# A change to a kernel

A Trainium2 kernel in raw Bass for eight cores. Each change is traced through the code before it is run; then its result is given, and at the end why.

## The inputs

The reference program's inputs, by name, type and shape, before any split over the cores:

~~~text
L0_attn_x: float32 [8, 2048, 2048]
L0_attn_Wq: float32 [2048, 2048]
L0_attn_Wk: float32 [2048, 2048]
L0_attn_Wv: float32 [2048, 2048]
L0_attn_Wg: float32 [2048, 16]
L0_attn_bg: float32 [16]
L0_attn_Wo: float32 [2048, 2048]
L0_attn_bo: float32 [2048]
L0_ffn_wq_gate: int32 [5632, 2048]
L0_ffn_s_gate: float32 [5632]
L0_ffn_wq_up: int32 [5632, 2048]
L0_ffn_s_up: float32 [5632]
L0_ffn_wq_down: int32 [2048, 5632]
L0_ffn_s_down: float32 [2048]
~~~

## The kernel

This version passes the check below. Parts that the changes do not touch are left out, as marked.

~~~python
import contextlib
import numpy as np
import concourse.bass as bass
import concourse.mybir as mybir
from concourse.bass_utils import run_bass_kernel_spmd
F32 = mybir.dt.float32
BF16 = mybir.dt.bfloat16
I32 = mybir.dt.int32
F16 = mybir.dt.float16
AF = mybir.ActivationFunctionType
ALU = mybir.AluOpType
E_LO = float(np.float64(0.0005) / 0.9995)
# ... lines 13 to 15 left out
L, DM, FH, H = 2048, 2048, 5632, 16
NC = L // 128
KT = DM // 128
HG, NG = 4, 4
SEQ = [(g, b * 4 + i) for b in range(4) for g in (0, 1) for i in range(4)]
SEQ += [(g, c) for g in (2, 3) for c in range(NC)]
NU = len(SEQ)
# ... lines 23 to 39 stand in the diff
        return nc.dram_tensor(name, shape, dt, kind=kind).ap()
    x_h = ext("x", [L, DM], F32)
    xT_h = ext("xT", [DM, L], F32)
    w_h = {p: ext("w" + p, [NG, 128, KT * 512], F32) for p in "qkv"}
    wg_h = ext("wg", [128, KT * H], F32)
# ... lines 45 to 51 stand in the diff
    sd_h = ext("sd", [128, DT], F32)
    rope_h = ext("rope", [L, 128], F32)
# ... lines 54 to 60 stand in the diff
    t1k, t2k, t1q, t2q = [at(n, 128, 512, F32, BASE + 81920 + i * 2048) for i, n in
                          enumerate(("t1k", "t2k", "t1q", "t2q"))]
    xnT = at("xnT", 128, KT * L, F16, R1)
    xb = [at("xb0", 128, DM, F32, YT + 8192), at("xb1", 128, DM, F32, W_SLOT[5])]
    xnb = at("xnb", 128, DM, F16, BASE + 90112)
    ys = [at(f"ys{i}", 128, HG * 512, BF16, YT + i * 4096) for i in range(4)]
    yto = [at(f"yto{i}", 128, HG * L, BF16, W_SLOT[i]) for i in range(3)]
    cur = [WB]
    def work(name, parts, cols, dt, nbytes):
        t = at(name, parts, cols, dt, cur[0])
        cur[0] += (nbytes + 15) // 16 * 16
        assert cur[0] <= 229344, name
        return t
# ... lines 74 to 87 left out
    rope = [work(f"rope{i}", 128, 128, F32, 512) for i in range(2)]
    lnp = [work(f"lnp{i}", 128, 4, F32, 16) for i in range(2)]
    dens = work("dens", 128, HG, F32, 16)
    rden = work("rden", 128, HG, F32, 16)
    bg_sb = work("bg_sb", H, 1, F32, 4)
    nbg = work("nbg", H, 1, F32, 4)
# ... lines 94 to 99 stand in the diff
    bscr = at("bscr", 16, 128, F32, cur[0])
    sg_sb = work("sg_sb", 128, FKT, F32, FKT * 4)
    su_sb = work("su_sb", 128, FKT, F32, FKT * 4)
    sd_sb = work("sd_sb", 128, DT, F32, DT * 4)
    bo_sb = work("bo_sb", 128, DT, F32, DT * 4)
# ... lines 105 to 119 stand in the diff
        return cnt(u, (NC - 1,))
    def n_smul(u):
        return cnt(u, (0, NC - 1))
    def before(u):
        kept = [i for i in range(u) if SEQ[i][0] % 2 == SEQ[u][0] % 2 and SEQ[i][1] < NC - 1]
# ... lines 125 to 135 left out
    with contextlib.ExitStack() as st:
        def sem(name):
            return st.enter_context(nc.semaphore(name))
        def sems(name, n):
            return [sem(f"{name}{i}") for i in range(n)]
        pb = [st.enter_context(nc.psum_tensor(f"pb{i}", [128, 512], F32)) for i in range(8)]
        pbh = [p[:].bitcast(BF16) for p in pb]
        pbx = [p[:].bitcast(F16) for p in pb]
        iota_done, eps_ve, const_ve, nbg_ve = sem("iota_done"), sem("eps_ve"), sem("const_ve"), sem("nbg_ve")
        small_in, bg_in, wg_in = sem("small_in"), sem("bg_in"), sem("wg_in")
        x_in, rope_in = sems("x_in", 2), sems("rope_in", 2)
        w_in = [sems(f"w_in{i}h", 2) for i in range(6)]
        ln_ve, std_act, xn_act, xt_mm, xnT_act = sem("ln_ve"), sem("std_act"), sem("xn_act"), sem("xt_mm"), sem("xnT_act")
        logit_mm, adec_mm, dec_ve, dec_exp = sem("logit_mm"), sem("adec_mm"), sem("dec_ve"), sem("dec_exp")
        k_mm, q_mm, v_mm = sem("k_mm"), sem("q_mm"), sem("v_mm")
        k_rot, q_rot = sem("k_rot"), sem("q_rot")
        k_add, q_add = sem("k_add"), sem("q_add")
        k_elu, q_elu = sem("k_elu"), sem("q_elu")
        k_fin, q_fin, v_fin = sem("k_fin"), sem("q_fin"), sem("v_fin")
        qkT_mm, qkT_act = sem("qkT_mm"), sem("qkT_act")
        score_mm, masked = sem("score_mm"), sem("masked")
        numer_mm, state_mm = sem("numer_mm"), sem("state_mm")
        den_ve, y_ve, s_add, s_mul, sb_act = sem("den_ve"), sem("y_ve"), sem("s_add"), sem("s_mul"), sem("sb_act")
# ... lines 159 to 171 stand in the diff
            return t[:].rearrange("p (h x j) -> p h x j", h=HG, x=2)
        def yT_cols(k, tb):
            g, a = k // HG, k % HG * 512
            if g == NG - 1:
                return ys[tb][:, a:a + 512]
            return yto[g][:, tb * 2048 + a:tb * 2048 + a + 512]
# ... lines 178 to 186 stand in the diff
                def weights(slot, p, g):
                    for hf in range(2):
                        c0 = hf * 8 * 512
                        e.dma_start(wsl[slot][:, c0:c0 + 4096], w_h[p][g, :, c0:c0 + 4096]
                                    ).then_inc(w_in[slot][hf], 16)
# ... lines 192 to 198 left out
                for w in range(NU + 2):
# ... lines 200 to 203 left out
                    if u >= 0 and SEQ[u][1] not in (0, NC - 1):
# ... lines 205 to 208 left out
                        e.tensor_tensor(s3, s3, aC[:, a0:a0 + HG][:, :, None].broadcast_to([128, HG, 129]),
                                        ALU.mult).then_inc(s_mul, 1)
                    if w < NU:
                        e.wait_ge(k_rot, w + 1)
                        e.tensor_tensor(t1k[:], t1k[:], t2k[:], ALU.add).then_inc(k_add, 1)
                        e.wait_ge(q_rot, w + 1)
                        e.tensor_tensor(t1q[:], t1q[:], t2q[:], ALU.add).then_inc(q_add, 1)
# ... lines 216 to 219 left out
                    if w in (27, 31):
# ... lines 221 to 225 left out
                        e.wait_ge(v_mm, w + 1)
                        weights(o + 2, "v", 2 + o // 3)
                    if w == 50:
                        e.wait_ge(xt_mm, 2 * NC)
                        e.dma_start(wob[0][:], wo_h[0, :, :]).then_inc(wo_in[0], 16)
                    if w == NU:
                        e.wait_ge(k_mm, NU)
# ... lines 233 to 252 stand in the diff
                    if t in (2, 3):
                        e.wait_ge(xn_act, t - 1)
                    elif t >= 4:
# ... lines 256 to 272 left out
                for w in range(NU + 2):
# ... lines 274 to 279 left out
                    if u >= 0 and SEQ[u][0] < NG - 1 and SEQ[u][1] % 4 == 3:
                        g, c = SEQ[u]
                        b, _ = block(u)
                        e.wait_ge(yT_act, u + 1)
                        e.dma_start(yt_sp[g, c // 4, :, :], ys[b][:]).then_inc(yt_out[b], 16)
                    if w == 40:
# ... lines 286 to 291 stand in the diff
                        for g in range(NG - 1):
                            e.wait_ge((k_mm, q_mm, v_mm)[g], 3 * NC)
                            e.dma_start(yto[g][:].rearrange("p (b f) -> p b f", b=4),
                                        yt_sp[g, :, :, :].rearrange("b p f -> p b f")).then_inc(yt_in[g], 16)
# ... lines 296 to 339 stand in the diff
                    slot = g % 2 * 3 + i
                    if u:
                        e.wait_ge((k_rot, q_rot, v_fin)[i], u)
                    for k in range(KT):
                        if c == 0 and k % 8 == 0:
                            e.wait_ge(w_in[slot][k // 8], 16 * (g // 2 + 1))
                        mm = e.matmul(pb[i][:], xcols(k, c), wsl[slot][:, k * 512:(k + 1) * 512],
                                      start=(k == 0), stop=(k == KT - 1))
                    mm.then_inc((k_mm, q_mm, v_mm)[i], 1)
                def logits(t, w):
# ... lines 350 to 353 left out
                    e.wait_ge(xnT_act, 2 * (t + 1))
                    for k in range(KT):
                        mm = e.matmul(pb[4][0:H, 0:128], wgb[:, k * H:(k + 1) * H], xcols(k, t),
                                      start=(k == 0), stop=(k == KT - 1))
                    mm.then_inc(logit_mm, 1)
                def decays(t, w):
                    if w >= 2:
                        e.wait_ge(yT_act, w - 1)
# ... lines 362 to 365 left out
                def transpose_x(t, w):
# ... lines 367 to 369 left out
                    if t:
                        e.wait_ge(xnT_act, 2 * t)
# ... lines 372 to 374 left out
                    for hf in range(2):
                        for k in range(8 * hf, 8 * hf + 8):
                            mm = e.transpose(pbx[6 - hf][:, (k % 8) * 128:(k % 8 + 1) * 128],
                                             xnb[:, k * 128:(k + 1) * 128], identx[:])
                        mm.then_inc(xt_mm, 1)
                def transpose_qk(u):
# ... lines 381 to 387 left out
                    for h in range(HG):
                        mm = e.transpose(pbh[3][:, h * 128:(h + 1) * 128], qb[:, h * 128:(h + 1) * 128], ident[:])
                    mm.then_inc(qkT_mm, 1)
                def transpose_y(u):
                    e.wait_ge(y_ve, u + 1)
                    for h in range(HG):
                        mm = e.transpose(pbh[7][:, h * 128:(h + 1) * 128], yb[:, h * 128:(h + 1) * 128], ident[:])
                    mm.then_inc(yT_mm, 1)
                def scores(u, gates):
# ... lines 397 to 401 left out
                    for h in range(HG):
                        mm = e.matmul(pb[4][:, h * 128:(h + 1) * 128],
                                      qkT[:, 512 + h * 128:512 + (h + 1) * 128],
                                      qkT[:, h * 128:(h + 1) * 128], start=True, stop=True)
                    mm.then_inc(score_mm, 1)
                def recur(u, w):
# ... lines 408 to 410 left out
                    if u:
                        e.wait_ge(yT_act, u)
                        e.wait_ge(y_ve, u)
                    for t in at_step(w):
                        e.wait_ge(xnT_act, 2 * (t + 1))
# ... lines 416 to 425 left out
                    for h in range(HG):
# ... lines 427 to 435 left out
                        mm = e.matmul(pb[5][:, h * 128:(h + 1) * 128], a, vb[u % 2][:, h * 128:(h + 1) * 128],
                                      start=(c == 0), stop=True)
                    mm.then_inc(numer_mm, 1)
                    if c == NC - 1:
                        return
                    for h in range(HG):
                        mm = e.matmul(pb[6][:, h * 128:(h + 1) * 128], kb[u % 2][:, h * 128:(h + 1) * 128],
                                      vb[u % 2][:, h * 128:(h + 1) * 128], start=True, stop=True)
                    mm.then_inc(state_mm, 1)
                def out_proj(dt, tb, k0, k1):
                    if k0 == 0:
# ... lines 447 to 452 left out
                        if dt >= 2:
                            e.wait_ge(wo_act, dt * 4 + tb - 7)
                        if dt == 0:
                            if tb == 0:
                                e.wait_ge(k_rot, NU)
                            if tb == 1:
                                e.wait_ge(q_rot, NU)
                            if tb == 3:
                                e.wait_ge(v_fin, NU)
                    for k in range(k0, k1):
                        mm = e.matmul(wo_bank(dt, tb)[:], wob[dt % 4][:, k * 128:(k + 1) * 128], yT_cols(k, tb),
                                      start=(k == 0), stop=(k == KT - 1))
                    if k1 == KT:
                        mm.then_inc(wo_mm, 1)
                for w in range(-1, NU + 2):
                    if 0 <= w < NU:
                        if SEQ[w][0] == 0:
                            e.wait_ge(xnT_act, 2 * (SEQ[w][1] + 1))
# ... lines 471 to 494 left out
                    if w == NU:
                        out_proj(0, 3, 0, 12)
                e.wait_ge(yT_act, NU)
                for tb in range(4):
                    out_proj(0, tb, 12, KT)
# ... lines 500 to 544 stand in the diff
                    b, n = x_buf(t)
                    e.wait_ge(x_in[b], 16 * n)
                    for i in range(4):
# ... lines 548 to 553 left out
                def scale_shift(t):
# ... lines 555 to 560 left out
                    e.tensor_scalar(out=p[:, 1:2], in0=mv[:, 0:1], scalar1=-1.0, scalar2=p[:, 0:1],
                                    op0=ALU.mult, op1=ALU.mult).then_inc(ln_ve, 1)
# ... lines 563 to 572 left out
                def decay_out(t):
                    cs = slice(t * H, (t + 1) * H)
                    e.wait_ge(adec_mm, t + 1)
                    e.tensor_copy(ainv[:, cs], pb[7][:, 400:416]).then_inc(dec_ve, 1)
                    e.tensor_copy(ainv_b[:, cs], pb[7][:, 400:416]).then_inc(dec_ve, 1)
                    e.reciprocal(aC[:, cs], pb[7][:, 416:432]).then_inc(dec_ve, 1)
                def rotate(u, b, t1, t2, rot, mm, fin):
# ... lines 580 to 582 left out
                    e.wait_ge(mm, u + 1)
# ... lines 584 to 590 left out
                    e.tensor_tensor(halves(t2)[:, :, 1, :], p4[:, :, 0, :],
                                    sn[:, None, :].broadcast_to([128, HG, 64]), ALU.mult).then_inc(rot, 1)
                def final_k(u):
# ... lines 594 to 597 left out
                    e.scalar_tensor_tensor(out=kb[u % 2][:], in0=t2k[:], scalar=1.0, in1=t1k[:],
                                           op0=ALU.min, op1=ALU.add).then_inc(k_fin, 1)
                def final_q(u):
# ... lines 601 to 603 left out
                    e.scalar_tensor_tensor(out=qb[:], in0=t2q[:], scalar=1.0, in1=t1q[:],
                                           op0=ALU.min, op1=ALU.add).then_inc(q_fin, 1)
                def final_v(u):
                    g, c = SEQ[u]
                    a0 = c * H + g * HG
                    e.wait_ge(v_mm, u + 1)
# ... lines 610 to 616 left out
                def mask_scores(u):
# ... lines 618 to 621 left out
                    e.tensor_tensor(heads(Am), heads(pb[4]), mask[:, None, :].broadcast_to([128, HG, 128]),
                                    ALU.mult).then_inc(masked, 1)
                def outputs(u):
# ... lines 625 to 627 left out
                    e.scalar_tensor_tensor(out=dens[:], in0=ainv[:, a0:a0 + HG], scalar=ATT_EPS,
                                           in1=pb[7][:, 256:260], op0=ALU.mult, op1=ALU.add).then_inc(den_ve, 1)
# ... lines 630 to 643 left out
                    e.tensor_tensor(heads(yb), heads(pb[5]), rden[:, :, None].broadcast_to([128, HG, 128]),
                                    ALU.mult).then_inc(y_ve, 1)
# ... lines 646 to 648 left out
                    if c == 0:
                        e.tensor_tensor(s3[:, :, 0:128], heads(pb[6]), ac.broadcast_to([128, HG, 128]), ALU.mult
                                        ).then_inc(s_add, 1)
                    else:
# ... lines 653 to 658 stand in the diff
                e.tensor_scalar(out=ident16[:], in0=t1k[0:16, 0:16], scalar1=0.0, scalar2=None, op0=ALU.is_equal)
                e.tensor_scalar(out=mask[:], in0=t1k[:, 0:128], scalar1=-0.5, scalar2=None, op0=ALU.is_gt
                                ).then_inc(const_ve, 1)
# ... lines 662 to 665 left out
                for w in range(-2, NU + 2):
# ... lines 667 to 680 left out
                    if 0 <= w < NU:
                        final_k(w)
                    for t in at_step(w + 1):
                        stats(t)
# ... lines 685 to 734 stand in the diff
                    g, c = SEQ[u]
                    if c:
                        e.wait_ge(s_mul, n_smul(u))
# ... lines 738 to 740 left out
                    e.activation(S_b[g % 2][:], S_f[g % 2][:], AF.Copy).then_inc(sb_act, 1)
                def qk_out(u):
# ... lines 743 to 745 left out
                    e.activation(qkT[:], pbh[3], AF.Copy).then_inc(qkT_act, 1)
                def y_out_(u):
# ... lines 748 to 752 left out
                    e.activation(ys[b][:].rearrange("p (h t) -> p h t", h=HG)[:, :, c % 4 * 128:(c % 4 + 1) * 128],
                                 pbh[7][:, 0:512].rearrange("p (h t) -> p h t", h=HG), AF.Copy
                                 ).then_inc(yT_act, 1)
                def deviation(t):
                    if t == 0:
                        e.wait_ge(eps_ve, 1)
                    e.wait_ge(ln_ve, 7 * t + 5)
                    e.activation(lnp[t % 2][:, 2:3], mv[:, 1:2], AF.Sqrt, bias=lneps[:]).then_inc(std_act, 1)
                def normalise(t):
# ... lines 762 to 764 left out
                    e.activation(xnb[:], xb[x_buf(t)[0]][:], AF.Identity, bias=lnp[t % 2][:, 1:2],
                                 scale=lnp[t % 2][:, 0:1]).then_inc(xn_act, 1)
# ... lines 767 to 795 left out
                e.wait_ge(small_in, 64)
                for dt in range(DT):
                    for tb in range(4):
                        e.wait_ge(wo_mm, dt * 4 + tb + 1)
                        if dt >= 2 and tb == 0:
# ... lines 801 to 819 stand in the diff
    t = np.arange(n, dtype=np.float32)
    freqs = (t[:, None] * inv[None, :]).astype(np.float32)
    cos = np.cos(freqs.astype(np.float64)).astype(np.float32)
    sin = np.sin(freqs.astype(np.float64)).astype(np.float32)
    return np.concatenate([cos, sin], axis=1)
def make_in_maps(x_full, wq, wk, wv, wg, bg, wo, bo, wqg, sg, wqu, su, wqd, sd):
    def f32(a):
        return np.ascontiguousarray(np.asarray(a, np.float32))
    def proj(w):
        return f32(np.asarray(w, np.float32).reshape(KT, 128, NG, 512).transpose(2, 1, 0, 3)
                   ).reshape(NG, 128, KT * 512)
    def stationary(w, nb, kb):
# ... lines 832 to 845 stand in the diff
    return [dict(base, x=f32(x_full[b]), xT=f32(x_full[b].T)) for b in range(x_full.shape[0])]
def kernel(L0_attn_x, L0_attn_Wq, L0_attn_Wk, L0_attn_Wv, L0_attn_Wg, L0_attn_bg,
           L0_attn_Wo, L0_attn_bo, L0_ffn_wq_gate, L0_ffn_s_gate, L0_ffn_wq_up,
           L0_ffn_s_up, L0_ffn_wq_down, L0_ffn_s_down):
    x = np.asarray(L0_attn_x, dtype=np.float32)
# ... lines 851 to 856 left out
~~~

## The check

Each version is built for the chip and then run in the instruction-level simulator with its race detector on. The run must end, and the outputs must be finite and agree with the reference within bounds. A version can fail by a data race, a semaphore race, a deadlock, NaN or inf, wrong values, a read of memory that it has not written, or a refusal by the build. The simulator fills memory that was never written with NaN and refuses most reads of bytes that still belong to an earlier tile.

## Change 1, to the kernel above

~~~diff
--- before.py
+++ after.py
@@ -23,17 +23,21 @@
 T_STEP = [t - 1 if t < 4 else 2 * t - 4 for t in range(NC)]
 DEC = 6
 FKT = FH // 128
-NSP = 21
+NB = FKT
+LH = L // 2
 DT = DM // 128
 BASE = 16512
 R1 = BASE + 94208
 R2 = BASE + 159744
-R3 = BASE + 180224
-R4 = BASE + 202752
+R4 = BASE + 204800
 R5 = BASE + 210944
 WB = BASE + 192512
 W_SLOT = [BASE + i * 16384 for i in range(5)] + [R2]
 YT = BASE + 176128
+RAW = [R2, R2 + 8192, BASE + 184320]
+SUMS = [BASE + 192512, BASE + 198656]
+GSET = [BASE + 151552, BASE + 176128]
+ORDER = (1, 2, 6, 7, 5, 4, 3)
 def build_program():
     nc = bass.Bass("TRN2", target_bir_lowering=False)
     def ext(name, shape, dt, kind="ExternalInput"):
@@ -45,7 +49,7 @@
     bg_h = ext("bg", [H, 1], F32)
     wo_h = ext("wo", [DT, 128, KT * 128], F32)
     bo_h = ext("bo", [128, DT], F32)
-    wgu_h = ext("wgu", [FKT, 128, 2 * KT * 128], I32)
+    wgu_h = ext("wgu", [NB, 128, 4096], I32)
     sg_h = ext("sg", [128, FKT], F32)
     su_h = ext("su", [128, FKT], F32)
     wd_h = ext("wd", [DT, 128, FKT * 128], I32)
@@ -54,7 +58,7 @@
     yT_h = ext("yT", [DM, L], F32, "ExternalOutput")
     yt_sp = ext("yt_sp", [NG - 1, 4, 128, HG * 512], BF16, "Internal")
     s_sp = ext("s_sp", [DT, 128, L], F32, "Internal")
-    gu_sp = ext("gu_sp", [NSP, 128, L], BF16, "Internal")
+    xn_sp = ext("xn_sp", [128, KT * LH], F16, "Internal")
     def at(name, parts, cols, dt, offset):
         return nc.alloc_sbuf_tensor_at(name, [parts, cols], dt, offset=offset, align_bytes=16)
     wsl = [at(f"wsl{i}", 128, KT * 512, BF16, o) for i, o in enumerate(W_SLOT)]
@@ -94,6 +98,7 @@
     bnst = work("bnst", 128, 24, F32, 96)
     mv = work("mv", 128, 2, F32, 8)
     lneps = work("lneps", 128, 1, F32, 4)
+    nzero = work("nzero", 128, 1, F32, 4)
     ident16 = work("ident16", 16, 16, F32, 64)
     wgb = work("wgb", 128, KT * H, BF16, KT * H * 2)
     cur[0] = max(cur[0], R5)
@@ -105,15 +110,16 @@
     wob = [at(f"wob{i}", 128, KT * 128, BF16, o) for i, o in
            enumerate([BASE + 90112] + [W_SLOT[3] + i * 4096 for i in range(3)])]
     sst = [at(f"sst{i}", 128, L, F32, W_SLOT[4] + i * 8192) for i in range(2)]
-    wgu = [at(f"wgu{i}", 128, 2 * KT * 128, F16, R2 + i * 8192) for i in range(2)]
-    stag = at("stag", 128, L, BF16, R2 + 16384)
-    gub = at("gub", 128, (FKT - NSP) * L, BF16, BASE)
-    gul = at("gul", 128, NSP * L, BF16, R1)
-    wdb = [at(f"wdb{i}", 128, FKT * 128, BF16, R3 + i * 11264) for i in range(2)]
-    gs = [at(f"gs{i}", 128, 512, F32, R4 + i * 2048) for i in range(2)]
-    ein_s = at("ein_s", 128, 512, F32, R4)
-    ein_x = at("ein_x", 128, 512, F32, R4 + 2048)
-    eg = [at(f"eg{i}", 128, 512, F32, R4 + 4096 + i * 2048) for i in range(2)]
+    xr = xnT[:, 0:KT * LH]
+    xt = at("xt", 128, 3 * 4096, F16, R1 + 32768)
+    raw = [at(f"raw{i}", 128, 4096, F16, o) for i, o in enumerate(RAW)]
+    wsum = [at(f"wsum{i}", 128, 3072, F16, o) for i, o in enumerate(SUMS)]
+    gset = [[at(f"gset{i}{j}", 128, 512, F32, o + j * 2048) for j in range(4)] for i, o in enumerate(GSET)]
+    gu = at("gu", 128, FKT * LH, BF16, BASE)
+    wdb = [at("wdb0", 128, FKT * 128, BF16, RAW[2]), at("wdb1", 128, FKT * 128, BF16, RAW[0])]
+    ein_s = [at(f"ein_s{i}", 128, 512, F32, GSET[0] + i * 2048) for i in range(2)]
+    ein_x = [at(f"ein_x{i}", 128, 512, F32, GSET[0] + 4096 + i * 2048) for i in range(2)]
+    eg = [at(f"eg{i}", 128, 512, F32, GSET[1] + i * 2048) for i in range(4)]
     def cnt(u, skip):
         return sum(1 for g, c in SEQ[:u + 1] if c not in skip)
     def n_state(u):
@@ -159,13 +165,17 @@
         yT_mm, yT_act = sem("yT_mm"), sem("yT_act")
         yt_out, yt_in = sems("yt_out", 2), sems("yt_in", 3)
         wo_in, wo_mm, wo_act, s_out = sems("wo_in", 4), sem("wo_mm"), sem("wo_act"), sems("s_out", 2)
-        gu_w, gu_sub = sems("gu_w", 2), sem("gu_sub")
-        gate_mm, up_mm, gate_act, gu_ve = sem("gate_mm"), sem("up_mm"), sem("gate_act"), sem("gu_ve")
-        spill = sems("spill", 4)
-        gu_in = sems("gu_in", 7)
-        wd_in, wd_sub = sems("wd_in", 2), sem("wd_sub")
+        xn_out, xr_in, xt_ve = sem("xn_out"), sem("xr_in"), sem("xt_ve")
+        raw_in, zero_act, prep_ve = sems("raw_in", 3), sem("zero_act"), sem("prep_ve")
+        p1_mm, p2_mm, p3_mm, p4_mm = sem("p1_mm"), sem("p2_mm"), sem("p3_mm"), sem("p4_mm")
+        p5_mm, p6_mm, p7_mm = sem("p5_mm"), sem("p6_mm"), sem("p7_mm")
+        e1_act, e2_ve, e3_ve, c5_ve = sem("e1_act"), sem("e2_ve"), sem("e3_ve"), sem("c5_ve")
+        c11_ve, c12_ve, c21_ve = sem("c11_ve"), sem("c12_ve"), sem("c21_ve")
+        silu11, silu12, silu21, silu22 = sem("silu11"), sem("silu12"), sem("silu21"), sem("silu22")
+        gu11, gu12, gu21, gu22 = sem("gu11"), sem("gu12"), sem("gu21"), sem("gu22")
+        wd_in, wd_sub = [sems(f"wd_in{i}h", 2) for i in range(2)], sem("wd_sub")
         down_mm, silu_act, mul_ve, add_ve = sem("down_mm"), sem("silu_act"), sem("mul_ve"), sem("add_ve")
-        es_in, ex_in, y_out = sem("es_in"), sem("ex_in"), sems("y_out", 2)
+        es_in, ex_in, y_out = sems("es_in", 2), sems("ex_in", 2), sems("y_out", 4)
         def heads(t):
             return t[:].rearrange("p (h j) -> p h j", h=HG)
         def halves(t):
@@ -178,9 +188,18 @@
         WO_BANK = [0, 1, 6, 2, 3, 4, 5, 7]
         def wo_bank(dt, tb):
             return pb[WO_BANK[(dt * 4 + tb) % 8]]
-        def hidden(k, tb):
-            t, i = (gul, k) if k < NSP else (gub, k - NSP)
-            return t[:, i * L + tb * 512:i * L + (tb + 1) * 512]
+        WO_LAST = [WO_BANK.index(b) for b in range(8)]
+        def slot_of(m, p):
+            return m // NB * (7 * NB + 2 * DT) + m % NB * 7 + ORDER.index(p)
+        def prod(m, p):
+            return pb[slot_of(m, p) % 8]
+        def e_slot(n):
+            return (n // (2 * DT) + 1) * 7 * NB + n
+        def etiles(m):
+            return gset[m % 2]
+        def gu_tile(m, i, j):
+            a = (m % NB // 2 * 2 + i) * LH + j * 512
+            return gu[:, a:a + 512]
         with nc.Block() as blk:
             @blk.gpsimd
             def _(e):
@@ -233,20 +252,36 @@
                         for dt in range(1, 4):
                             e.dma_start(wob[dt][:], wo_h[dt, :, :]).then_inc(wo_in[dt], 16)
                         e.wait_ge(v_mm, NU)
-                        for ht in range(2):
-                            e.dma_start(wgu[ht][:], wgu_h[ht, :, :]).then_inc(gu_w[ht], 16)
+                        for m in range(2):
+                            e.dma_start(raw[m][:], wgu_h[m, :, :]).then_inc(raw_in[m], 16)
                 for dt in range(4, DT):
                     e.wait_ge(wo_mm, 4 * (dt - 3))
                     e.dma_start(wob[dt % 4][:], wo_h[dt, :, :]).then_inc(wo_in[dt % 4], 16)
-                e.wait_ge(wo_mm, 4 * DT)
-                for dt in range(2):
-                    e.dma_start(wdb[dt][:], wd_h[dt, :, :]).then_inc(wd_in[dt], 16)
-                for ht in range(2, FKT):
-                    e.wait_ge(up_mm, 4 * (ht - 1))
-                    e.dma_start(wgu[ht % 2][:], wgu_h[ht, :, :]).then_inc(gu_w[ht % 2], 16)
-                for dt in range(2, DT):
-                    e.wait_ge(down_mm, 4 * (dt - 1))
-                    e.dma_start(wdb[dt % 2][:], wd_h[dt, :, :]).then_inc(wd_in[dt % 2], 16)
+                for tp in range(2):
+                    for m in range(tp * NB, (tp + 1) * NB):
+                        if m < 2:
+                            continue
+                        if m == 2:
+                            e.wait_ge(wo_mm, 4 * DT)
+                        elif m == NB:
+                            e.wait_ge(down_mm, 2 * DT - 2)
+                        elif m in (NB + 1, NB + 2):
+                            e.wait_ge(down_mm, 2 * DT)
+                        else:
+                            e.wait_ge(p3_mm, m - 2)
+                        e.dma_start(raw[m % 3][:], wgu_h[m % NB, :, :]).then_inc(raw_in[m % 3], 16)
+                    for dt in range(DT):
+                        d = tp * DT + dt
+                        for hf in range(2):
+                            if dt == 0:
+                                e.wait_ge(p3_mm, ((NB - 2, NB - 1), (2 * NB - 1, 2 * NB - 1))[tp][hf])
+                            elif dt == 1:
+                                e.wait_ge(p3_mm, (tp + 1) * NB)
+                            else:
+                                e.wait_ge(down_mm, 2 * (d - 1))
+                            a = hf * 22 * 128
+                            e.dma_start(wdb[dt % 2][:, a:a + 2816], wd_h[dt, :, a:a + 2816]
+                                        ).then_inc(wd_in[dt % 2][hf], 16)
             @blk.sync
             def _(e):
                 def x_load(t):
@@ -286,6 +321,9 @@
                         e.wait_ge(adec_mm, NC)
                         for t, h in ((sg_sb, sg_h), (su_sb, su_h), (sd_sb, sd_h), (bo_sb, bo_h)):
                             e.dma_start(t[:], h).then_inc(small_in, 16)
+                    if w == 44:
+                        e.wait_ge(xnT_act, 2 * NC)
+                        e.dma_start(xn_sp, xnT[:, KT * LH:2 * KT * LH]).then_inc(xn_out, 16)
                     if w == 54:
                         for b in range(2):
                             e.wait_ge(yt_out[b], 16 * 6)
@@ -296,44 +334,36 @@
                 for dt in range(DT):
                     e.wait_ge(wo_act, 4 * (dt + 1))
                     e.dma_start(s_sp[dt, :, :], sst[dt % 2][:]).then_inc(s_out[dt % 2], 16)
-                for j in range(4 * NSP):
-                    tb = j % 4
-                    e.wait_ge(gu_ve, j + 1)
-                    e.dma_start(gu_sp[j // 4, :, tb * 512:(tb + 1) * 512], stag[:, tb * 512:(tb + 1) * 512]
-                                ).then_inc(spill[tb], 16)
-                for tb in range(4):
-                    e.wait_ge(spill[tb], 16 * NSP)
-                e.wait_ge(up_mm, 4 * FKT)
-                for i in range(7):
-                    e.dma_start(gul[:].rearrange("p (k f) -> p k f", f=L)[:, 3 * i:3 * i + 3, :],
-                                gu_sp.rearrange("k p f -> p k f")[:, 3 * i:3 * i + 3, :]
-                                ).then_inc(gu_in[i], 16)
                 for i in range(2):
                     e.wait_ge(s_out[i], 16 * DT // 2)
-                e.wait_ge(gu_ve, 4 * FKT)
-                for n in range(4 * DT):
-                    dt, tb = n // 4, n % 4
-                    if n:
-                        e.wait_ge(mul_ve, n)
-                    e.dma_start(ein_s[:], s_sp[dt, :, tb * 512:(tb + 1) * 512]).then_inc(es_in, 16)
-                    if n:
-                        e.wait_ge(add_ve, n)
-                    e.dma_start(ein_x[:], xT_h[dt * 128:(dt + 1) * 128, tb * 512:(tb + 1) * 512]
-                                ).then_inc(ex_in, 16)
-                    if n:
-                        m = n - 1
-                        e.dma_start(yT_h[m // 4 * 128:(m // 4 + 1) * 128, m % 4 * 512:(m % 4 + 1) * 512],
-                                    eg[m % 2][:]).then_inc(y_out[m % 2], 16)
-                m = 4 * DT - 1
-                e.wait_ge(add_ve, m + 1)
-                e.dma_start(yT_h[m // 4 * 128:(m // 4 + 1) * 128, m % 4 * 512:(m % 4 + 1) * 512],
-                            eg[m % 2][:]).then_inc(y_out[m % 2], 16)
-                for i in range(2):
-                    e.wait_ge(y_out[i], 16 * 2 * DT)
+                for tp in range(2):
+                    if tp == 0:
+                        e.wait_ge(xn_out, 16)
+                        e.wait_ge(p3_mm, NB)
+                        e.dma_start(xr, xn_sp).then_inc(xr_in, 16)
+                    for done in (gu11, gu12, gu21, gu22):
+                        e.wait_ge(done, (tp + 1) * NB // 2)
+                    for i in range(2 * DT + 1):
+                        n = tp * 2 * DT + i
+                        dt, c0 = i // 2, tp * LH + i % 2 * 512
+                        if i < 2 * DT:
+                            if n >= 2:
+                                e.wait_ge(add_ve, n - 1)
+                            e.dma_start(ein_s[n % 2][:], s_sp[dt, :, c0:c0 + 512]).then_inc(es_in[n % 2], 16)
+                            e.dma_start(ein_x[n % 2][:], xT_h[dt * 128:(dt + 1) * 128, c0:c0 + 512]
+                                        ).then_inc(ex_in[n % 2], 16)
+                        if i:
+                            dt, c0 = (i - 1) // 2, tp * LH + (i - 1) % 2 * 512
+                            e.wait_ge(add_ve, n)
+                            e.dma_start(yT_h[dt * 128:(dt + 1) * 128, c0:c0 + 512], eg[(n - 1) % 4][:]
+                                        ).then_inc(y_out[(n - 1) % 4], 16)
+                for i in range(4):
+                    e.wait_ge(y_out[i], 16 * DT)
             @blk.tensor
             def _(e):
                 def xcols(k, t):
-                    return xnT[:, k * L + t * 128:k * L + (t + 1) * 128]
+                    a = (t // 8 * KT + k) * LH + t % 8 * 128
+                    return xnT[:, a:a + 128]
                 def project(u, p):
                     g, c = SEQ[u]
                     i = "kqv".index(p)
@@ -500,45 +530,54 @@
                 for dt in range(1, DT):
                     for tb in range(4):
                         out_proj(dt, tb, 0, KT)
-                for j in range(4 * FKT):
-                    ht, tb = j // 4, j % 4
-                    if tb == 0:
-                        e.wait_ge(gu_sub, ht + 1)
-                    for w, done in ((0, gate_mm), (1, up_mm)):
-                        b = (2 * j + w) % 8
-                        if j >= 4:
-                            e.wait_ge((gate_act, gu_ve)[w], j - 3)
-                        elif j == 0 and w == 0:
-                            e.wait_ge(wo_act, 4 * DT)
-                        for k in range(KT):
-                            a = (w * KT + k) * 128
-                            mm = e.matmul(pb[b][:], wgu[ht % 2][:, a:a + 128],
-                                          xnT[:, k * L + tb * 512:k * L + (tb + 1) * 512],
-                                          start=(k == 0), stop=(k == KT - 1))
-                        mm.then_inc(done, 1)
-                e.wait_ge(wd_sub, 2)
-                for k in range(NSP, FKT):
-                    for b in range(8):
-                        if k == NSP:
-                            e.wait_ge(gu_ve, 4 * FKT - 3 + b // 2)
-                        e.matmul(pb[b][:], wdb[b // 4][:, k * 128:(k + 1) * 128], hidden(k, b % 4),
-                                 start=(k == NSP), stop=False)
-                for n in range(8):
-                    for k in range(NSP):
-                        if n == 0 and k % 3 == 0:
-                            e.wait_ge(gu_in[k // 3], 16)
-                        mm = e.matmul(pb[n][:], wdb[n // 4][:, k * 128:(k + 1) * 128], hidden(k, n % 4),
-                                      start=False, stop=(k == NSP - 1))
-                    mm.then_inc(down_mm, 1)
-                for n in range(8, 4 * DT):
-                    dt = n // 4
-                    if n % 4 == 0:
-                        e.wait_ge(wd_sub, dt + 1)
-                    e.wait_ge(silu_act, n - 7)
-                    for k in range(FKT):
-                        mm = e.matmul(pb[n % 8][:], wdb[dt % 2][:, k * 128:(k + 1) * 128], hidden(k, n % 4),
-                                      start=(k == 0), stop=(k == FKT - 1))
-                    mm.then_inc(down_mm, 1)
+                def bank_free(n):
+                    if n < 8:
+                        e.wait_ge(wo_act, 4 * DT - 7 + WO_LAST[n])
+                        return
+                    tp, q = divmod(n - 8, 7 * NB + 2 * DT)
+                    if q >= 7 * NB:
+                        e.wait_ge(silu_act, tp * 2 * DT + q - 7 * NB + 1)
+                        return
+                    m, p = tp * NB + q // 7, ORDER[q % 7]
+                    done, times = {1: (e1_act, 1), 2: (c11_ve, 1), 6: (e2_ve, 1), 7: (e3_ve, 1),
+                                   5: (c5_ve, 2), 4: (c21_ve, 1), 3: (c12_ve, 1)}[p]
+                    e.wait_ge(done, times * (m + 1))
+                def product(m, p, wt, a, x, b, step):
+                    bank_free(slot_of(m, p))
+                    for k in range(8):
+                        mm = e.matmul(prod(m, p)[:], wt[:, a + k * 128:a + (k + 1) * 128],
+                                      x[:, b + k * step:b + k * step + 512],
+                                      start=(k == 0), stop=(k == 7))
+                    return mm
+                for tp in range(2):
+                    for m in range(tp * NB, (tp + 1) * NB):
+                        r, z = raw[m % 3], wsum[m % 2]
+                        e.wait_ge(zero_act, m + 1)
+                        if m % NB == 0:
+                            e.wait_ge(xt_ve, 4 * (tp + 1))
+                        product(m, 1, r, 0, xr, 0, LH).then_inc(p1_mm, 1)
+                        product(m, 2, r, 1024, xr, 8 * LH, LH).then_inc(p2_mm, 1)
+                        e.wait_ge(prep_ve, 4 * m + 2)
+                        product(m, 6, z, 0, xt, 4096, 512).then_inc(p6_mm, 1)
+                        e.wait_ge(prep_ve, 4 * m + 3)
+                        product(m, 7, z, 1024, xr, 512, LH).then_inc(p7_mm, 1)
+                        product(m, 5, r, 2048, xt, 0, 512).then_inc(p5_mm, 1)
+                        product(m, 4, r, 3072, xt, 8192, 512).then_inc(p4_mm, 1)
+                        e.wait_ge(prep_ve, 4 * m + 4)
+                        product(m, 3, z, 2048, xr, 8 * LH + 512, LH).then_inc(p3_mm, 1)
+                    for i in range(2 * DT):
+                        n = tp * 2 * DT + i
+                        dt = i // 2
+                        bank_free(e_slot(n))
+                        for k in range(FKT):
+                            if i % 2 == 0 and k % 22 == 0:
+                                e.wait_ge(wd_sub, 2 * (tp * DT + dt) + k // 22 + 1)
+                            if i == 0 and k in (0, FKT - 2):
+                                e.wait_ge(gu12, (tp + 1) * NB // 2 - (k == 0))
+                            a = k * LH + i % 2 * 512
+                            mm = e.matmul(pb[e_slot(n) % 8][:], wdb[dt % 2][:, k * 128:(k + 1) * 128],
+                                          gu[:, a:a + 512], start=(k == 0), stop=(k == FKT - 1))
+                        mm.then_inc(down_mm, 1)
             @blk.vector
             def _(e):
                 def stats(t):
@@ -653,6 +692,7 @@
                         e.tensor_tensor(s3[:, :, 0:128], s3[:, :, 0:128], heads(pb[6]), ALU.add
                                         ).then_inc(s_add, 1)
                 e.memset(lneps[:], LN_EPS).then_inc(eps_ve, 1)
+                e.memset(nzero[:], -128.0).then_inc(eps_ve, 1)
                 e.wait_ge(iota_done, 1)
                 e.tensor_scalar(out=ident[:], in0=t1k[:, 0:128], scalar1=0.0, scalar2=None, op0=ALU.is_equal)
                 e.tensor_scalar(out=identx[:], in0=t1k[:, 0:128], scalar1=0.0, scalar2=None, op0=ALU.is_equal)
@@ -685,50 +725,122 @@
                     if 0 <= w < NU:
                         final_v(w)
                         final_q(w)
-                def sub_gu(ht):
-                    e.wait_ge(gu_w[ht % 2], 16 * (ht // 2 + 1))
-                    e.tensor_scalar(out=wgu[ht % 2][:], in0=wgu[ht % 2][:], scalar1=128.0, scalar2=None,
-                                    op0=ALU.subtract).then_inc(gu_sub, 1)
-                def sub_wd(dt):
-                    e.wait_ge(wd_in[dt % 2], 16 * (dt // 2 + 1))
-                    e.tensor_scalar(out=wdb[dt % 2][:], in0=wdb[dt % 2][:], scalar1=128.0, scalar2=None,
-                                    op0=ALU.subtract).then_inc(wd_sub, 1)
-                sub_gu(0)
-                sub_gu(1)
-                sub_wd(0)
-                sub_wd(1)
-                for j in range(4 * FKT):
-                    ht, tb = j // 4, j % 4
-                    if ht < NSP:
-                        o = stag[:, tb * 512:(tb + 1) * 512]
-                        if ht:
-                            e.wait_ge(spill[tb], 16 * ht)
-                    else:
-                        a = (ht - NSP) * L + tb * 512
-                        o = gub[:, a:a + 512]
-                    e.wait_ge(up_mm, j + 1)
-                    e.wait_ge(gate_act, j + 1)
-                    e.scalar_tensor_tensor(out=o, in0=pb[(2 * j + 1) % 8][:], scalar=su_sb[:, ht:ht + 1],
-                                           in1=gs[j % 2][:], op0=ALU.mult, op1=ALU.mult).then_inc(gu_ve, 1)
-                    if tb == 1 and 1 <= ht < FKT - 1:
-                        sub_gu(ht + 1)
-                for n in range(4 * DT):
-                    dt = n // 4
-                    if n % 4 == 1 and 1 <= dt < DT - 1:
-                        sub_wd(dt + 1)
-                    e.wait_ge(silu_act, n + 1)
-                    e.wait_ge(es_in, 16 * (n + 1))
-                    e.tensor_tensor(eg[n % 2][:], eg[n % 2][:], ein_s[:], ALU.mult).then_inc(mul_ve, 1)
-                    e.wait_ge(ex_in, 16 * (n + 1))
-                    e.wait_ge(mul_ve, n + 1)
-                    e.tensor_tensor(eg[n % 2][:], eg[n % 2][:], ein_x[:], ALU.add).then_inc(add_ve, 1)
+                def x_sums(tp):
+                    def q(i, j):
+                        return xr.rearrange("p (k t) -> p k t", t=LH)[:, 8 * i:8 * i + 8, 512 * j:512 * j + 512]
+                    t1, t2, t4 = [xt[:, i * 4096:(i + 1) * 4096].rearrange("p (k t) -> p k t", t=512)
+                                  for i in range(3)]
+                    e.tensor_tensor(t1, q(0, 1), q(0, 0), ALU.subtract).then_inc(xt_ve, 1)
+                    e.wait_ge(xt_ve, 4 * tp + 1)
+                    e.tensor_tensor(t2, q(1, 1), t1, ALU.subtract).then_inc(xt_ve, 1)
+                    e.tensor_tensor(q(0, 1), q(1, 1), q(0, 1), ALU.subtract).then_inc(xt_ve, 1)
+                    e.wait_ge(xt_ve, 4 * tp + 2)
+                    e.tensor_tensor(t4, q(1, 0), t2, ALU.subtract).then_inc(xt_ve, 1)
+                def sum1(m):
+                    r = raw[m % 3]
+                    e.wait_ge(zero_act, m + 1)
+                    e.tensor_tensor(r[:, 2048:3072], r[:, 2048:3072], r[:, 3072:4096], ALU.add
+                                    ).then_inc(prep_ve, 1)
+                def sum2(m):
+                    r, z = raw[m % 3], wsum[m % 2]
+                    e.wait_ge(prep_ve, 4 * m + 1)
+                    if m >= 2:
+                        e.wait_ge(p6_mm, m - 1)
+                    e.tensor_tensor(z[:, 0:1024], r[:, 2048:3072], r[:, 0:1024], ALU.subtract
+                                    ).then_inc(prep_ve, 1)
+                def sum3(m):
+                    r, z = raw[m % 3], wsum[m % 2]
+                    e.wait_ge(prep_ve, 4 * m + 2)
+                    if m >= 2:
+                        e.wait_ge(p7_mm, m - 1)
+                    e.tensor_tensor(z[:, 1024:2048], r[:, 3072:4096], z[:, 0:1024], ALU.subtract
+                                    ).then_inc(prep_ve, 1)
+                def sum4(m):
+                    r, z = raw[m % 3], wsum[m % 2]
+                    e.wait_ge(prep_ve, 4 * m + 2)
+                    if m >= 2:
+                        e.wait_ge(p3_mm, m - 1)
+                    e.tensor_tensor(z[:, 2048:3072], r[:, 1024:2048], z[:, 0:1024], ALU.subtract
+                                    ).then_inc(prep_ve, 1)
+                def prepare(m):
+                    sum1(m)
+                    sum2(m)
+                    sum3(m)
+                    sum4(m)
+                def result(m, p, mm, old, i, new, signal, used):
+                    if m % 2 == 0 and m >= 2:
+                        e.wait_ge(used, m // 2)
+                    e.wait_ge(mm, m + 1)
+                    e.wait_ge(*old)
+                    e.tensor_tensor(etiles(m)[new][:], prod(m, p)[:], etiles(m)[i][:], ALU.add
+                                    ).then_inc(signal, 1)
+                def gate_times_up(m, i, j, t, done, gate, signal):
+                    if m % 2:
+                        h = m % NB // 2 * 2 + i
+                        e.wait_ge(*done)
+                        e.wait_ge(gate, m // 2 + 1)
+                        e.scalar_tensor_tensor(out=gu_tile(m, i, j), in0=etiles(m)[t][:], scalar=su_sb[:, h:h + 1],
+                                               in1=etiles(m - 1)[t][:], op0=ALU.mult, op1=ALU.mult
+                                               ).then_inc(signal, 1)
+                def sub_wd(d):
+                    for hf in range(2):
+                        w = wdb[d % 2][:, hf * 2816:(hf + 1) * 2816]
+                        e.wait_ge(wd_in[d % 2][hf], 16 * (d // 2 + 1))
+                        e.tensor_scalar(out=w, in0=w, scalar1=128.0, scalar2=None, op0=ALU.subtract
+                                        ).then_inc(wd_sub, 1)
+                e.wait_ge(v_mm, NU)
+                e.wait_ge(xn_out, 16)
+                x_sums(0)
+                e.wait_ge(yT_act, NU)
+                prepare(0)
+                e.wait_ge(small_in, 64)
+                for tp in range(2):
+                    for i in range(NB):
+                        m = tp * NB + i
+                        result(m, 6, p6_mm, (e1_act, m + 1), 0, 1, e2_ve, gu12)
+                        e.wait_ge(e2_ve, m + 1)
+                        result(m, 2, p2_mm, (e1_act, m + 1), 0, 0, c11_ve, gu11)
+                        result(m, 7, p7_mm, (e2_ve, m + 1), 1, 2, e3_ve, gu21)
+                        gate_times_up(m, 0, 0, 0, (c11_ve, m + 1), silu11, gu11)
+                        if i < NB - 1:
+                            sum1(m + 1)
+                        result(m, 5, p5_mm, (e3_ve, m + 1), 2, 3, c5_ve, gu22)
+                        if i < NB - 1:
+                            sum2(m + 1)
+                        result(m, 5, p5_mm, (e2_ve, m + 1), 1, 1, c5_ve, gu12)
+                        if i < NB - 1:
+                            sum3(m + 1)
+                        gate_times_up(m, 1, 1, 3, (c5_ve, 2 * m + 1), silu22, gu22)
+                        result(m, 4, p4_mm, (e3_ve, m + 1), 2, 2, c21_ve, gu21)
+                        if i < NB - 1:
+                            sum4(m + 1)
+                        gate_times_up(m, 1, 0, 2, (c21_ve, m + 1), silu21, gu21)
+                        result(m, 3, p3_mm, (c5_ve, 2 * m + 2), 1, 1, c12_ve, gu12)
+                        gate_times_up(m, 0, 1, 1, (c12_ve, m + 1), silu12, gu12)
+                    sub_wd(tp * DT)
+                    for i in range(2 * DT):
+                        n = tp * 2 * DT + i
+                        t = eg[n % 4]
+                        e.wait_ge(silu_act, n + 1)
+                        e.wait_ge(es_in[n % 2], 16 * (n // 2 + 1))
+                        e.tensor_tensor(t[:], t[:], ein_s[n % 2][:], ALU.mult).then_inc(mul_ve, 1)
+                        e.wait_ge(ex_in[n % 2], 16 * (n // 2 + 1))
+                        e.wait_ge(mul_ve, n + 1)
+                        e.tensor_tensor(t[:], t[:], ein_x[n % 2][:], ALU.add).then_inc(add_ve, 1)
+                        if i % 2 == 0 and i // 2 < DT - 1:
+                            sub_wd(tp * DT + i // 2 + 1)
+                        if tp == 0 and i == 6:
+                            e.wait_ge(xr_in, 16)
+                            x_sums(1)
+                        if tp == 0 and i == 2 * DT - 2:
+                            prepare(NB)
             @blk.scalar
             def _(e):
                 def x_out(t):
                     for hf in range(2):
                         e.wait_ge(xt_mm, 2 * t + hf + 1)
-                        x3 = xnT[:].rearrange("p (k l) -> p k l", k=KT)
-                        e.activation(x3[:, 8 * hf:8 * hf + 8, t * 128:(t + 1) * 128],
+                        x3 = xnT[:].rearrange("p (b k l) -> p b k l", b=2, k=KT)[:, t // 8, :, :]
+                        e.activation(x3[:, 8 * hf:8 * hf + 8, t % 8 * 128:(t % 8 + 1) * 128],
                                      pbx[6 - hf].rearrange("p (k l) -> p k l", k=8), AF.Copy
                                      ).then_inc(xnT_act, 1)
                 def state_out(u):
@@ -801,19 +913,53 @@
                             e.wait_ge(s_out[dt % 2], 16 * (dt // 2))
                         e.activation(sst[dt % 2][:, tb * 512:(tb + 1) * 512], wo_bank(dt, tb)[:], AF.Identity,
                                      bias=bo_sb[:, dt:dt + 1]).then_inc(wo_act, 1)
-                for j in range(4 * FKT):
-                    ht = j // 4
-                    e.wait_ge(gate_mm, j + 1)
-                    if j >= 2:
-                        e.wait_ge(gu_ve, j - 1)
-                    e.activation(gs[j % 2][:], pb[(2 * j) % 8][:], AF.Silu, scale=sg_sb[:, ht:ht + 1]
-                                 ).then_inc(gate_act, 1)
-                for n in range(4 * DT):
-                    e.wait_ge(down_mm, n + 1)
-                    if n >= 2:
-                        e.wait_ge(y_out[n % 2], 16 * (n // 2))
-                    e.activation(eg[n % 2][:], pb[n % 8][:], AF.Silu, scale=sd_sb[:, n // 4:n // 4 + 1]
-                                 ).then_inc(silu_act, 1)
+                def zero_point(m):
+                    e.wait_ge(raw_in[m % 3], 16 * (m // 3 + 1))
+                    e.activation(raw[m % 3][:], raw[m % 3][:], AF.Identity, bias=nzero[:]).then_inc(zero_act, 1)
+                def keep(m):
+                    if m >= 2:
+                        e.wait_ge(gu11, m // 2)
+                    e.wait_ge(p1_mm, m + 1)
+                    e.activation(etiles(m)[0][:], prod(m, 1)[:], AF.Copy).then_inc(e1_act, 1)
+                def gate(m, i, t, done, signal):
+                    h = m % NB // 2 * 2 + i
+                    e.wait_ge(*done)
+                    e.activation(etiles(m)[t][:], etiles(m)[t][:], AF.Silu, scale=sg_sb[:, h:h + 1]
+                                 ).then_inc(signal, 1)
+                for tp in range(2):
+                    if tp == 0:
+                        e.wait_ge(eps_ve, 2)
+                        zero_point(0)
+                    for i in range(NB):
+                        m = tp * NB + i
+                        if tp == 1 and i == 0:
+                            e.wait_ge(add_ve, 2 * DT)
+                        if i == 1:
+                            if tp == 0:
+                                e.wait_ge(wo_mm, 4 * DT)
+                            else:
+                                for b in range(4):
+                                    e.wait_ge(y_out[b], 16 * DT // 2)
+                        keep(m)
+                        if i % 2:
+                            gate(m - 1, 1, 2, (c21_ve, m), silu21)
+                            gate(m - 1, 0, 1, (c12_ve, m), silu12)
+                        if i < NB - 1:
+                            zero_point(m + 1)
+                        if i % 2 == 0:
+                            gate(m, 0, 0, (c11_ve, m + 1), silu11)
+                            gate(m, 1, 3, (c5_ve, 2 * m + 1), silu22)
+                    for done in (gu11, gu12, gu21, gu22):
+                        e.wait_ge(done, (tp + 1) * NB // 2)
+                    for i in range(2 * DT):
+                        n = tp * 2 * DT + i
+                        if tp == 0 and i == 2 * DT - 2:
+                            zero_point(NB)
+                        e.wait_ge(down_mm, n + 1)
+                        if n >= 4:
+                            e.wait_ge(y_out[n % 4], 16 * (n // 4))
+                        e.activation(eg[n % 4][:], pb[e_slot(n) % 8][:], AF.Silu, scale=sd_sb[:, i // 2:i // 2 + 1]
+                                     ).then_inc(silu_act, 1)
     return nc
 def make_rope_tables(n):
     inv = (1.0 / (10000.0 ** (np.arange(64, dtype=np.float64) / 64.0))).astype(np.float32)
@@ -832,14 +978,16 @@
         return np.asarray(w).reshape(nb, 128, kb, 128).transpose(0, 3, 2, 1)
     def columns(a):
         return f32(np.asarray(a, np.float32).reshape(-1, 128).T)
-    gu = np.stack([stationary(np.asarray(w, np.int32), FKT, KT) for w in (wqg, wqu)], axis=2)
+    def quarters(w):
+        return np.asarray(w, np.int32).reshape(NB // 2, 2, 128, 2, 8, 128).transpose(0, 5, 1, 3, 4, 2)
+    gu = np.stack([quarters(w) for w in (wqg, wqu)], axis=1)
     base = dict(
         wq=proj(wq), wk=proj(wk), wv=proj(wv),
         wg=f32(np.asarray(wg, np.float32).reshape(KT, 128, H).transpose(1, 0, 2)).reshape(128, KT * H),
         bg=f32(np.asarray(bg).reshape(H, 1)),
         wo=f32(stationary(np.asarray(wo, np.float32).T, DT, KT)).reshape(DT, 128, KT * 128),
         bo=columns(bo), sg=columns(sg), su=columns(su), sd=columns(sd),
-        wgu=np.ascontiguousarray(gu, np.int32).reshape(FKT, 128, 2 * KT * 128),
+        wgu=np.ascontiguousarray(gu, np.int32).reshape(NB, 128, 4096),
         wd=np.ascontiguousarray(stationary(np.asarray(wqd, np.int32), DT, FKT)).reshape(DT, 128, FKT * 128),
         rope=make_rope_tables(L),
     )
~~~

### Trace

1. Hunks in order.
 - Constants: `NSP` and `R3` go, `R4` moves; `RAW`, `SUMS`, `GSET`, `ORDER` arrive.
 - DRAM: `wgu` becomes [44,128,4096]; `xn_sp` replaces `gu_sp`.
 - SBUF: new `nzero`, `xr`, `xt`, `raw`, `wsum`, `gset`, `gu`, `wdb`, `ein_*`, `eg`.
 - Semaphores: the `gate_mm`/`spill`/`gu_in` family gives way to `p1_mm`..`p7_mm`, `prep_ve`, `gu11`.. and others.
 - GpSimd: raw and down weight loads. Sync: `xn_out` store at w=44, spill block removed, `xr` reload, output loop. Tensor: seven products and the down projection. Vector: sums, results, products of gate and up. Scalar: zero point, gates, SiLU. Host: quarter layout.

2. Addresses relative to BASE. `gu` is 44·1024·2 = 90112 bytes, 0..90112. `xr` 94208..126976, `xt` 126976..151552, `gset[0]` 151552..159744, `raw0` 159744, `raw1` 167936, `gset[1]` 176128, `raw2` 184320..192512, `wsum` 192512..198656..204800. `wdb0` is 184320..195584 (raw2 and part of wsum0); `wdb1` is 159744..171008 (raw0 and part of raw1). `nzero` sits in the work area, partly allocated in lines left out, so its distance from `wsum` cannot be formed; only the later `max(cur[0], R5)` is visible.

3. Does the arithmetic hold? The host layout gives A11, A12, A21, A22 per 128x4096 block, even m gate and odd m up. `sum1` makes S1=A21+A22, `sum2` S2=S1-A11, `sum3` A22-S2 = A11-A21, `sum4` A12-S2. `x_sums` gives T1=B12-B11, T2=B22-T1, T3=B22-B12 and B21-T2. Then P1+P2=C11, P1+P6+P5+P3=C12, P1+P6+P7+P4=C21 (P4 already carries the sign), P1+P6+P7+P5=C22. Tiles 0, 1, 2, 3 receive exactly these. Weight sums are small integers, exact in fp16. Values close.

4. PSUM. Slots rotate over 8 banks. For n<8, `wo_act` must reach 57+`WO_LAST[n]`, the last evacuation of that bank. Slot 8 (m=0, p=2) waits `e1_act` 1, the reader of slot 0. For p=5 `times` is 2, covering both reads. Down slot 340-8 waits through `silu_act`. Closed.

5. Vector tiles. `result` for p=4 overwrites tile 2, read by the first p=5 result. For even m no `c5_ve` wait lies between, but `sum3(m+1)` waits `prep_ve` 4(m+1)+2, met by `sum2(m+1)`, issued after that read; Vector is a strict FIFO. For odd m, `gate_times_up(m, 1, 1, 3, (c5_ve, 2*m+1)...)` waits directly. Reuse for m=2 waits `used` 1, set at m=1. Closed.

6. Could the queues lock? Load m+1 waits `p3_mm` m-1, hence m-2 is complete, the last user of that raw slot. ACT at odd m keeps m, then gates m-1, whose `c21_ve`, `c12_ve` counts are m and already due. `sum1(m+1)` needs `zero_act` m+2, issued after those gates. At the boundary, `zero_point(44)` needs raw_in[2] = 240, that is 15 loads (2,5,..,44); its load waits `down_mm` 30, reached before SiLU 30. No cycle.

7. Weight overlays. `wdb0` half 0 waits `p3_mm` 42, so m=41, the last raw2 user, is done. Half 1 reaches wsum0 and waits 43, so m=42 is done. `wdb1` waits 44. In pass two, 87 covers m=86 (raw2, wsum0). `prepare(44)` writes wsum0 after `silu_act` 31, beyond `wdb0`'s last use at n=29. Closed.

8. xnT. The store at w=44 waits all of `xnT_act`; `x_sums(0)` waits `xn_out` and `v_mm` NU. The reload waits `p3_mm` 44; `x_sums(1)` waits `xr_in`. `gset[1]` over `ys0/ys1` waits `wo_mm` 64 in ACT at i=1, and raw2 over `ys2/ys3` at m=2. In pass two `y_out` 128 on four semaphores protects `eg`, and `add_ve` 32 protects `ein`. Closed.

9. `gu` over the attention tenants. `yto` (0..49152) and `wob` (49152..61440) are released by `wo_mm` 64, which `keep(1)` waits. `sst` is at 65536..81920, that is gu rows h=32..39. Its readers are the Sync DMAs `e.dma_start(s_sp[dt, :, :], sst[dt % 2][:]).then_inc(s_out[dt % 2], 16)`. Who waits for them before `gate_times_up` at m=33 writes row 32? ACT waits `s_out[dt % 2]` at `16 * (dt // 2)` only up to dt=15, giving 112, so the stores of dt=14 and dt=15 are uncovered. The full count 128 is waited by Sync alone.

10. Does Sync pass that on? After `for i in range(2): e.wait_ge(s_out[i], 16 * DT // 2)` its next signal is `xr_in`, issued after `p3_mm` 44. Vector first waits `xr_in` in the down loop, after every gu write of pass one. Writers of rows 32..39 at m=33..39 wait only `p*_mm`, `e*`, `c*`, `gu*`, `silu*`, `prep_ve`; these lead to Tensor, ACT, Vector and GpSimd loads, none to the last two stores.

11. Was this ordered before? Old gub rows also overlaid `sst`, at ht=37, and Vector had waited `spill[tb]` up to `16 * ht` for ht=20. Those spill DMAs followed the stores on the same Sync queue. The Trainium skill's DMA page says that when a later descriptor in one queue of one engine completes, an earlier one has finished reading, though not writing. That is an ordering for a read, provided both DMAs use the same engines; the spill removal took it away. Nothing replaces it.

12. How wide is the gap? 33 blocks of 56 matmuls run between the last `wo_act` and m=33, so in time the stores are long finished. A detector that follows order rather than overlap still finds sst reads and gu writes unordered.

13. Remaining: `eps_ve` reaches 2 from Vector in order, and `deviation` needs only the first. `y_out` ends at 256 on each of four. The down projection needs `gu12` 21 for k<42 and 22 after; `gu12` is the last of its pair. Closed.

14. Weighing: arithmetic, banks, counts and queues close. The one open item is the dt=14 and dt=15 `s_sp` stores reading `sst` against the Vector writes of gu rows 32..39. It is unordered on every schedule by the printed waits, though distant in time, so detection is not certain. Forecast: a data race, with a fair chance that the check does not see it.

Verdict before the run: it fails with a data race (chance of passing: 42 in 100).

### Result

The version failed with a data race.

~~~text
RaceCondition: Single-core race (core 0)
WRITE(gu_120) without proper synchronization with prior op READ(sst0_104) that updates s_out0 to 128, but this WRITE only waited on s_out0 >= 112. The prior op is SDMA packets on HWDGE queue of SP (qSPDynamicHW) engines 0,1,2,3,4,5,6,7,8,9,10,11,12,13,14,15 (#115 on engine 0).
Prior Instruction I-1099 :  SP DMACopy out=[dt.float32@s_sp_set+3670016:[[2048, 128], [1, 2048]]] in=[dt.float32@sst0_104_set:[[2048, 128], [1, 2048]]] queue=qSPDynamicHW mode=Copy oob_is_err=True cce_op=AluOpType.bypass single_packet=False ant_dge_precooked=True  update:S[s_out0]+=16
Current Instruction I-22722 : DVE TensorScalarPtr out=[dt.bfloat16@gu_120_set+32768:[[45056, 128], [1, 512]]] in=[dt.float32@gset10_116_set:[[512, 128], [1, 512]], dt.float32@su_sb_97_set+32:[[44, 128], [1, 1]], dt.float32@gset00_112_set:[[512, 128], [1, 512]]] op0=AluOpType.mult reverse0=False op1=AluOpType.mult reverse1=False apply_transpose=False is_tensor_scalar_addr=False is_scalar_tensor_tensor=True is_tensor_tensor_scan=False negate_second_output=False  update:S[gu11]++1
~~~

## Trying a fix

Steps 9 to 11 found it. The read is Sync's store at `s_sp` offset 3670016, which is dt=14 and raises `s_out0` to 128; the write is `gu` at 32768, row 32, at m=33, ordered only by the 112 that ACT waited for. The dt=15 store and rows 36 to 39 need the same full wait, which Vector must supply.

~~~diff
--- before.py
+++ after.py
@@ -798,4 +798,7 @@
                     for i in range(NB):
                         m = tp * NB + i
+                        if m == 33:
+                            for b in range(2):
+                                e.wait_ge(s_out[b], 16 * DT // 2)
                         result(m, 6, p6_mm, (e1_act, m + 1), 0, 1, e2_ve, gu12)
                         e.wait_ge(e2_ve, m + 1)
~~~

Both `s_out` semaphores end at 128, so the wait at m=33 covers every `sst` store before `gu` rows 32 to 39 are written. The stores depend only on `wo_act`, complete before the products start, so no cycle arises and no count changes. What remains is a fault the first one hid: `nzero` lies in a work area partly left out and might meet `wsum`, and pass two has not been reached by the report. Neither looks likely. Chance of passing: 85 in 100.

The patched version passed the check.

The run confirms that the two full waits remove the race, and that neither a cycle nor an `nzero` clash appears; the patched version was not run on a chip. It cures the fault. Rows 36 to 39 get their order earlier than needed. The forecast's "which Vector must supply" is too strict: ACT could wait before `keep(33)`, because the Vector writes at m=33 follow a wait for `e1_act` 34.

## Why change 1 failed

The rule that decides the case comes from the message: the write had waited for 112 of `s_out0`, the store raises it to 128, and a wait below that count does not show the store done. The Trainium skill's DMA page allows a weaker order for a read: once a later descriptor in the same queue of one engine completes, an earlier one has finished reading. That is the order the spills could supply before the change. On a chip the order is missing too, but about 33 blocks of 56 matmuls separate the accesses, so whether a chip would be harmed is unclear, and it was not run on one.

The trace in hindsight. Steps 9 to 11 decided it. Steps 9 and 11 hold, and step 10 holds but for its list of waits.

Step 4 is false in "Slot 8 (m=0, p=2)": `slot_of(1, 2)` = 7+1 = 8, so m is 1; its wait on `e1_act` 1 is right. Step 10 is false in "wait only `p*_mm`, `e*`, `c*`, `gu*`, `silu*`, `prep_ve`": `sum1` also waits `zero_act` on Vector in that stretch; it reaches back to ACT and the loads, not to the last stores, so the finding stands.

The doubt in steps 12 and 14, whether distance in time hides the race, is settled: the detector goes by order. Step 2 left the work area to unprinted lines; the patched version passed with it as it stands. Step 1 is loose in "`wgu` becomes [44,128,4096]": `FKT` is 44 and `2 * KT * 128` is 4096, so the shape was that already and only the layout of its contents changes.

To carry over. When a change deletes DMAs that followed a store on the same queue, list the waits on their semaphores and check whether one of them was all that ordered the store's read before a later overwrite of the source buffer. Check that the buffer's reuse guard reaches the last store's count, here 128 and not 112, or that some other wait orders the last store's read before the overwrite.
